# A change to a kernel

A Trainium2 kernel in raw Bass. Each change is traced through the code before it is run; then its result is given, and at the end why.

## The inputs

From the reference program:

~~~python
kernel_name = 'mk_gnn_resnorm_d4_gnn_r8_aa80c3'
~~~

The reference program's inputs, by name, type and shape:

~~~text
x: float32 [256, 768]
src: int32 [4352]
dst: int32 [4352]
edge_type_3: int32 [4352]
edge_type_34: int32 [4352]
L0_gnn_query_embs: float32 [8, 64, 768]
L0_gnn_W_rel1: float32 [3, 768, 768]
L0_gnn_W_root1: float32 [768, 768]
L0_gnn_b1: float32 [768]
L0_gnn_W_rel2: float32 [3, 768, 768]
L0_gnn_W_root2: float32 [768, 768]
L0_gnn_b2: float32 [768]
L0_gnn_Wg: float32 [768, 1536]
L0_gnn_bg: float32 [768]
L0_gnn_Wq: float32 [768, 1536]
L0_gnn_bq: float32 [768]
L1_gnn_W: float32 [768, 768]
L1_gnn_b: float32 [768]
L2_gnn_W1: float32 [3, 768, 768]
L2_gnn_q1: float32 [768, 4]
L2_gnn_k1: float32 [768, 4]
L2_gnn_b1: float32 [768]
L2_gnn_W2: float32 [3, 768, 768]
L2_gnn_q2: float32 [768, 1]
L2_gnn_k2: float32 [768, 1]
L2_gnn_b2: float32 [768]
L3_gnn_W_rel: float32 [34, 768, 768]
L3_gnn_W_root: float32 [768, 768]
L3_gnn_b_rgcn: float32 [768]
L3_gnn_W_gcn: float32 [768, 768]
L3_gnn_b_gcn: float32 [768]
~~~

## The kernel

This version passes the check below. Parts that the changes do not touch are left out, as marked.

~~~python
from contextlib import ExitStack
from itertools import product
import concourse.bass as bass
from concourse import mybir
P = 128
F32 = mybir.dt.float32
F32R = mybir.dt.float32r
BF16 = mybir.dt.bfloat16
I32 = mybir.dt.int32
ALU = mybir.AluOpType
ACT = mybir.ActivationFunctionType
AX = mybir.AxisListType
NODES, FEAT, EDGES = 256, 768, 4352
NT = NODES // P
KC = FEAT // P
# ... lines 16 to 22 left out
UNITS = NT * 3
UB = 2 * QUADS
STEPS = UNITS * UB
# ... lines 26 to 37 left out
R3, R34 = 3, 34
# ... lines 39 to 47 left out
def build(nc, A):
    with ExitStack() as ctx:
        def sb(name, shape, dt=F32):
            return ctx.enter_context(nc.sbuf_tensor(name, shape, dt))
        def sem(name):
            return ctx.enter_context(nc.semaphore(name))
        PS = ctx.enter_context(nc.psum_tensor("PS", [P, 8, 512], F32))
        at_w = (nc.sbuf_base + 63) // 64 * 64
        W = [sb(f"W{i}", [P, KC, FEAT]) for i in range(2)]
# ... lines 57 to 71 left out
        def put(name, shape, dt, at):
            return nc.alloc_sbuf_tensor_at(name, shape, dt, offset=base + int(at * 1024))
        MT = [put(f"MT{i}", [P, KC, NODES], F32, 6 * i) for i in range(2)]
        CNT = put("CNT", [P, R3, NT, NODES], F32, 12)
        NRM = put("NRM", [P, R3, NT, NODES], F32, 18)
        arena = put("arena", [P, 14848], F32, 41)
        selmem = put("selmem", [P, 3072], F32, 99)
# ... lines 79 to 87 left out
        qkR = put("qkR", [2 * HEADS1, R3 * NODES], F32, 36)
# ... lines 89 to 100 left out
        QH = [put(f"QH{h}", [P, UNITS, GATE_B, THIRD], F32R, 24 + 24 * h) for h in range(2)]
        SIGS, SIGP = (view(arena, 7936 + 1024 * i, 1024) for i in range(2))
        PRD = [view(arena, 9984 + 1024 * i, 1024) for i in range(2)] + [put(f"PRD{i}", [P, 1024], F32, 92 + 4 * i)[:] for i in (2, 3)]
        PRDP = [put(f"PRDP{i}", [P, 1024], F32, 4 * i)[:] for i in range(2)]
        QD = [view(arena, 12032 + 1024 * i, 1024) for i in range(2)]
        qiT, tanhT = put("qiT", [P, KC, NODES], F32, 100)[:], MT[0][:]
        alphaT = hqT = xT[:]
        qiN = hN
        qT = [MT[0], MT[1]]
        def tiles3(bank):
            return PS[:, bank:bank + 3, :].rearrange("p b n -> p (b n)").rearrange("p (t q f) -> p t q f", t=NT, q=3)
        def query_rows(part, t, j, h):
            return QH[h][HQ * part:HQ * part + HQ, 3 * t:3 * t + 3].rearrange("p q (c j) f -> p j c q f", j=2)[:, j]
        def query_sums(t, j, h):
            return tiles3(3 * t)[QLEN * j + HQ * h:QLEN * j + HQ * h + HQ]
# ... lines 116 to 121 stand in the diff
        XR = view(arena, 0, 4608).rearrange("p (r t f) -> p r t f", r=R3, t=NT)
        XT = view(arena, 4608, 4608).rearrange("p (r k n) -> p r k n", r=R3, k=KC)
        QKB = view(arena, 4608, 2 * FEAT)
        QKC = QKB.rearrange("p (f c) -> p c f", c=2)
        SEEN = [view(arena, 6144 + FEAT * i, FEAT) for i in range(4)]
        SC = [view(arena, 9216 + 768 * i, 768) for i in range(2)]
        EX = [view(arena, 10752 + 768 * i, 768) for i in range(2)]
        TS = [put(f"T{x}", [P, KC, NODES], F32R, 6 * i) for i, x in enumerate(("hi", "lo"))]
        WT = [[put(f"WT{x}{b}", [P, KC, THIRD], F32R, 12 + 12 * b + 6 * i) for b in range(2)] for i, x in enumerate(("hi", "lo"))]
        PT = [view(arena, 12288 + 768 * i, 768).rearrange("p (c n) -> p c n", c=R3 * NT) for i in range(2)]
        SEL = put("SEL", [P, QUADS, P], F32R, 96)
# ... lines 133 to 141 left out
        WS = [[put(f"W{x}{q}", [P, KC, HALF], F32R, 41 + 18 * q + 9 * i) for q in range(3)] for i, x in enumerate(("hi", "lo"))]
        MS = [[put(f"M{x}{b}", [P, KC, NODES], F32R, (95 if b else 0) + 6 * i) for b in range(2)] for i, x in enumerate(("hi", "lo"))]
        XS = [nc.alloc_sbuf_tensor_at(f"X{x}", [P, NT, FEAT], F32R, offset=at_h + 6144 * i) for i, x in enumerate(("hi", "lo"))]
        BB = put("BB", [P, NT * NODES], F32R, 12)
        CT = [put(f"CT{j}", [P, NODES], F32R, 14 + j) for j in range(2)]
        YS = [[put(f"Y{x}{b}", [P, HALF], F32R, 16 + 3 * b + 1.5 * i) for b in range(2)] for i, x in enumerate(("hi", "lo"))]
        OS = [put(f"OS{j}", [P, 2, NODES], BF16, 22 + j) for j in range(2)]
        OT = [put(f"OT{j}", [P, 2, P], BF16, 107 + 0.5 * j) for j in range(2)]
        SLB = put("SLB", [P, R34 * NODES], BF16, 24)
        COLS34 = 2 * R34
        PROW = put("PROW", [P, EC, P], BF16, 72)
        PCOL = put("PCOL", [P, EC, COLS34], BF16, 80.5)
        PVAL = put("PVAL", [P, EC, COLS34, 2], BF16, 100)
# ... lines 155 to 164 left out
        S1L = put("S1L", [P, EC, NODES], BF16, 24)
# ... lines 166 to 173 left out
        w_used = sem("w_used")
# ... lines 175 to 182 left out
        agg_done, mt_copied = sem("agg_done"), sem("mt_copied")
        q_done, qg_hi, qg_ready = sem("q_done"), sem("qg_hi"), sem("qg_ready")
        relu_done = sem("relu_done")
        hg_hi, hg_ready, hg_copied = sem("hg_hi"), sem("hg_ready"), sem("hg_copied")
        sums_done, attn_done, prod_done, red_done = sem("sums_done"), sem("attn_done"), sem("prod_done"), sem("red_done")
        pool_prod = sem("pool_prod")
        qi_copied, qi_turned, qiT_copied, tanh_done = sem("qi_copied"), sem("qi_turned"), sem("qiT_copied"), sem("tanh_done")
        alpha_done, gate_part, part_turned = sem("alpha_done"), sem("gate_part"), sem("part_turned")
        aq_summed = sem("aq_summed")
        relu_bias_in, xs1_hi, xs1_ready = sem("relu_bias_in"), sem("xs1_hi"), sem("xs1_ready")
        wr_hi, wr_ready, wr_used = sem("wr_hi"), sem("wr_ready"), sem("wr_used")
        hq_done, hq_copied, aq_done = sem("hq_done"), sem("hq_copied"), sem("aq_done")
        h_turned, hN_ready = sem("h_turned"), sem("hN_ready")
        var_ready, sd_ready, ln_done, x_turned, xT_ready = (sem(n) for n in ("var_ready", "sd_ready", "ln_done", "x_turned", "xT_ready"))
        gcn_scaled, gcn_sum = sem("gcn_scaled"), sem("gcn_sum")
        cn_turned, cn_copied = sem("cn_turned"), sem("cn_copied")
        rows_done, xT_dve, gcn_act, gcn_dve, evicted = (sem(n) for n in ("rows_done", "xT_dve", "gcn_act", "gcn_dve", "evicted"))
        wl_hi, wl_ready, wl_used = sem("wl_hi"), sem("wl_ready"), sem("wl_used")
        hs_hi, hs_ready, mt_hi = sem("hs_hi"), sem("hs_ready"), sem("mt_hi")
        wt_hi, wt_ready, wt_used, ts_ready = sem("wt_hi"), sem("wt_ready"), sem("wt_used"), sem("ts_ready")
        xr_copied, xr_turned, xrT_copied = sem("xr_copied"), sem("xr_turned"), sem("xrT_copied")
        qk_done, qkn_copied = sem("qk_done"), sem("qkn_copied")
        key_spread, score_done, max_ready, exp_done = sem("key_spread"), sem("score_done"), sem("max_ready"), sem("exp_done")
        p_ready, p_turned, pt_copied, att_sum, att_done = (sem(n) for n in ("p_ready", "p_turned", "pt_copied", "att_sum", "att_done"))
        elu_min, elu_exp = sem("elu_min"), sem("elu_exp")
        qkr_copied, rows_turned = sem("qkr_copied"), sem("rows_turned")
        qkb_in, row_half, qk_made = sem("qkb_in"), sem("row_half"), sem("qk_made")
        ts_hi, xrT_act = sem("ts_hi"), sem("xrT_act")
        def dve_turned(j):
            return j + 1 if j < 7 else j
        enc_done, bias_scaled, rel_done = sem("enc_done"), sem("bias_scaled"), sem("rel_done")
        run_ready, offs_done, d1_ready, c34_done, slots_ready, bad_ready, bad_summed, flag_ready = (
# ... lines 215 to 232 left out
        def _(sp):
            for i, n in enumerate(("src", "dst", "t3", "t34")):
# ... lines 235 to 238 left out
            for m, w in enumerate(stream):
                if m in (6, 13):
# ... lines 241 to 243 left out
                    else:
                        sp.wait_ge(wl_used, 3 * (R3 + 1))
                    for h in range(2):
                        queries(g, 0, h)
                if m in (9, 16):
                    g = m // 16
                    for u, h in product(range(1, UNITS), range(2)):
                        past = g * STEPS + (u - 1) * UB + (h + 1) * QUADS
# ... lines 252 to 256 left out
                elif m in (3, 4, 5, 6):
                    sp.wait_ge(wr_used, 3 * (m - 2))
                    sp.sem_inc(w_used, 1)
                else:
                    sp.wait_ge(w_used, m - 1)
                if m == 0:
                    for q in range(3):
                        cols = slice(q * THIRD, (q + 1) * THIRD)
                        sp.dma_start(W[0][:, :, cols], turned(w)[:, :, cols]).then_inc(w_in[0] if q == 2 else first_in[q], 16)
                else:
                    sp.dma_start(W[m % 2][:], turned(w)).then_inc(w_in[m % 2], 16)
            for n in range(2 * R34):
                r, q = divmod(n, 2)
                if n < 4:
                    if q == 0:
                        sp.wait_ge(w_used, FIRST34 - 1 + r)
                else:
                    sp.wait_ge(w_lo, n - 3)
                cols = slice(q * HALF, (q + 1) * HALF)
                sp.dma_start(W[(FIRST34 + r) % 2][:, :, cols], turned(A["L3_rel"][r])[:, :, cols]).then_inc(rel_w_in[r % 2][q], 16)
            m = FIRST34 + R34
            sp.wait_ge(w_lo, 2 * R34 - 2)
            sp.dma_start(W[m % 2][:], turned(A["L3_gcn"])).then_inc(w_in[m % 2], 16)
# ... lines 280 to 284 left out
        def _(pool):
# ... lines 286 to 317 left out
            nc.gpsimd.tensor_tensor(BG[32:33, :], biasN[32:33, 5, :], BG[32:33, :].bitcast(F32), ALU.subtract).then_inc(bg_ready, 1)
# ... lines 319 to 322 left out
            def third_lo_first(w):
                part = third_turned(WR[(1 + w // 3) % 2], w % 3)
                pool.wait_ge(wr_hi, w + 1)
                nc.gpsimd.tensor_tensor(part, third_turned(W[(1 + w // 3) % 2], w % 3), WH[(w + 1) % 3][:].bitcast(F32),
                                        ALU.subtract).then_inc(wr_ready, 1)
# ... lines 328 to 332 left out
            for i, n in enumerate(("b1", "b2", "bq")):
# ... lines 334 to 342 left out
            for i, n in enumerate(("b_gcn", "L1_b", "L2_b1", "L2_b2", "b_rgcn")):
                pool.dma_start(biasN[:, i, :], A[n].partition_broadcast(P)).then_inc(small_in, 16)
            for g in range(2):
                pool.wait_ge(hg_ready, GATE_B * (g + 1))
                pool.dma_start(QH[1][64:P], QH[0][64:P]).then_inc(hg_copied, 16)
                for c in range(2, STEPS, 4):
# ... lines 349 to 351 left out
                    pool.wait_ge(attn_done, g * STEPS + c + 1)
                    if k >= 2:
                        pool.wait_ge(red_done, g * STEPS + c - 7)
# ... lines 355 to 361 left out
        def _(pe):
            def weights(m):
# ... lines 364 to 367 left out
            def natural(bank, T, Wm, first=True, last=True, ready=None, tile_sem=None):
                for t in range(NT):
                    if t and tile_sem:
                        mm.then_inc(tile_sem, 1)
                    for h in range(2):
                        for k in range(KC):
                            if ready and t == h == 0 and k % 2 == 0:
                                ready(k // 2)
                            mm = pe.matmul(PS[:, bank + 2 * t + h, 0:HALF], T[:, k, t * P:(t + 1) * P],
                                           Wm[:, k, h * HALF:(h + 1) * HALF],
                                           start=first and k == 0, stop=last and k == KC - 1, skip_group_check=not first)
                return mm
            def turned_product(bank, T, Wm, first=True, last=True, between=None, ready=None, bank_sem=None):
                for m in range(KC):
                    if between and m:
                        between(m - 1)
                    for k in range(KC):
                        if ready and m == 0 and k % 2 == 0:
                            ready(k // 2)
                        mm = pe.matmul(PS[:, bank + m // 2, (m % 2) * NODES:(m % 2 + 1) * NODES], Wm[:, k, m * P:(m + 1) * P],
                                       T[:, k, :], start=first and k == 0 and m % 2 == 0,
                                       stop=last and k == KC - 1 and m % 2 == 1, skip_group_check=True)
# ... lines 390 to 425 left out
            def natural3(T, Wm, bank=0, first=False, last=False, tiles=range(NT), thirds=range(3), ready=None):
                for t in tiles:
                    for q in thirds:
                        at = 3 * t + q
                        out = PS[:, bank + at // 2, (at % 2) * THIRD:(at % 2 + 1) * THIRD]
                        for k in range(KC):
                            if ready and at == 0 and k % 2 == 0:
                                ready(k // 2)
                            mm = pe.matmul(out, T[:, k, t * P:(t + 1) * P], Wm[:, k, q * THIRD:(q + 1) * THIRD],
                                           start=first and k == 0 and at % 2 == 0,
                                           stop=last and k == KC - 1 and at % 2 == 1, skip_group_check=True)
                return mm
            def aggregate(n, x, nrm):
                for j in range(3):
                    if not isinstance(n, int) or n * 3 + j > 1:
                        pe.wait_ge(mt_copied, n * 3 + j - 1)
# ... lines 442 to 462 left out
            for u in range(2):
                for bank, at, f, n in ((0, 0, 0, 512), (1, 0, 512, 256), (1, 256, 0, 256), (2, 0, 256, 512)):
                    pe.matmul(PS[:, 3 * u + bank, at:at + n], ROWS2[:], BG[:, f:f + n], start=at == 0, stop=False,
                              skip_group_check=True)
            pe.wait_ge(q_in[0], 16)
            for q in range(3):
                pe.wait_ge(w_in[0] if q == 2 else first_in[q], 16)
                mm = natural3(qT[0], W[0], last=True, thirds=[q])
            mm.then_inc(q_done, 1)
            for c in range(EC):
                h, i = divmod(c, EHALF)
                pe.wait_ge(chunk_ready, c + 1)
                for s in range(NT):
                    mm = pe.matmul(PS[:, 6 + h, s * NODES:(s + 1) * NODES], S1[:, c, s * P:(s + 1) * P], E[1][:, c, :],
                                   start=i == 0 and s == 0, stop=i == EHALF - 1 and s == NT - 1, skip_group_check=True)
# ... lines 478 to 492 left out
            natural3(qT[1], W[0], bank=3, last=True, tiles=[0])
            spread_counts(2, CNT[:, 2], bank=7)
            natural3(qT[1], W[0], bank=3, last=True, tiles=[1]).then_inc(w_used, 1)
            pe.wait_ge(qg_ready, 4)
            def first_product(p):
                turn = 0
                T = (TS[0], xTR if p == 0 else TS[1])
                for q in range(3):
                    w = 3 * p + q
                    pe.wait_ge(wr_ready, w + 1)
                    Wq = (WH[(w + 1) % 3], third_turned(WR[(1 + p) % 2], q))
                    for ks in ((0, 1, 2, 3), (4, 5)) if q == 0 else (range(KC),):
                        for c in range(2):
                            for k in ks:
                                if q == 0 and c == 0 and k % 2 == 0:
                                    if p:
                                        pe.wait_ge(mt_copied, 3 * (p - 1) + k // 2 + 1)
                                    elif k == 0:
                                        pe.wait_ge(xs1_ready, 1)
                                for a, b in ((0, 0), (1, 0), (0, 1)):
                                    mm = pe.matmul(PS[:, q, c * NODES:(c + 1) * NODES], Wq[b][:, k, c, :], T[a][:, k, :],
                                                   start=p == 0 and k == 0 and a == b == 0 and c == 0,
                                                   stop=p == R3 and k == KC - 1 and b == 1 and c == 1, skip_group_check=True)
                            if q == 2 and c == 1:
                                continue
                            if p == R3 and (q or c):
# ... lines 519 to 543 stand in the diff
                if g == 0:
                    pe.wait_ge(x_in, 32)
                    first_product(0)
                else:
# ... lines 548 to 554 stand in the diff
                        pe.wait_ge(nrm_ready, R3)
                    n = g * R3 + r
                    aggregate(n, src, NRM[:, r])
                    if g == 0:
                        if r == R3 - 1:
                            look_up_slots(0)
                        first_product(r + 1)
                    else:
                        split_product(r + 1)
                    if n == 0:
                        pe.wait_ge(qg_ready, 8)
# ... lines 566 to 583 left out
                if g:
                    pe.wait_ge(w_used, m0 + 4)
                weights(m0 + 4)
                if g == 0:
                    pe.wait_ge(slot_found, EC)
                natural3(hT, W[(m0 + 4) % 2], bank=3, first=True, last=True,
                         ready=lambda j: pe.wait_ge(relu_done, 3 * g + j + 1)).then_inc(w_used, 1)
                if g == 0:
                    sort_edges()
                def sums(c):
                    u, h, i = c // UB, c // QUADS % 2, c % QUADS
                    if c >= 3:
                        if in_psum(c - 3):
                            pe.wait_ge(prod_done, by_dve(g * STEPS + c - 2))
                        else:
                            pe.wait_ge(attn_done, g * STEPS + c - 2)
# ... lines 600 to 607 left out
                def reduce(c):
                    u, i = divmod(c, UB)
                    if on_pool(c):
                        pe.wait_ge(pool_prod, by_pool(g * STEPS + c) + 1)
                        made = PRDP[by_pool(c) % 2]
                    else:
                        pe.wait_ge(prod_done, by_dve(g * STEPS + c) + 1)
# ... lines 615 to 620 left out
                    mm.then_inc(red_done, 1)
# ... lines 622 to 628 left out
                weights(m0 + 5)
                turned_product(0, hT, W[(m0 + 5) % 2], between=first_sums, bank_sem=hq_done).then_inc(w_used, 1)
# ... lines 631 to 636 left out
                for c in range(2, STEPS + 4, 2):
                    if c < STEPS:
# ... lines 639 to 643 left out
                    if c == STEPS:
                        pe.wait_ge(qi_copied, UNITS * (g + 1) - 1)
                        turn_sums(0)
                        turn_sums(1)
                weights(m0 + 6)
                Wq2 = W[(m0 + 6) % 2]
                def alpha_part(m, ks):
                    for k in ks:
                        mm = pe.matmul(PS[:, m // 2, (m % 2) * NODES:(m % 2 + 1) * NODES], Wq2[:, k, m * P:(m + 1) * P], qiT[:, k, :],
                                       start=k == 0 and m % 2 == 0, stop=k == KC - 1 and m % 2 == 1, skip_group_check=True)
                    return mm
                for j in range(2):
                    pe.wait_ge(qiT_copied, 3 * g + j + 1)
                    for m in range(2):
# ... lines 658 to 672 stand in the diff
                if g == 1:
                    keep_busy(18, 3)
                    pe.wait_ge(gate_part, 6)
                    turn_part(2).then_inc(part_turned, 1)
            def x_ready(n):
                def ready(j):
                    if j == 1:
                        pe.wait_ge(xT_dve, n - 1)
                    else:
                        pe.wait_ge(xT_ready, 2 * n - 3 + j // 2)
                return ready
# ... lines 684 to 690 left out
            def gcn_sums(n):
                for s in range(NT):
                    pe.wait_ge(gcn_scaled, 2 * n - 1 + s)
                    for k in range(KC):
                        mm = pe.matmul(PS[:, sums_bank(n) + k // 2, (k % 2) * NODES:(k % 2 + 1) * NODES], hN[:, s, k * P:(k + 1) * P], AI[:, s, :],
                                       start=s == 0 and k % 2 == 0, stop=s == NT - 1 and k % 2 == 1, skip_group_check=True)
# ... lines 697 to 707 left out
            weights(m)
            natural(4, hT, W[m % 2], ready=sums_ready(1), tile_sem=rows_done).then_inc(w_used, 1)
# ... lines 710 to 735 left out
            def rows(n, bank, after_second=None):
                for q in range(3):
# ... lines 738 to 741 left out
                    for t in range(NT):
                        at = 3 * t + q
                        for i, (k, (a, b)) in enumerate(product(range(KC), ((0, 0), (1, 0), (0, 1)))):
                            if n % R3 == 0 and at == 0 and i % 6 == 0:
                                pe.wait_ge(ts_ready, n + k // 2 + 1)
                            mm = pe.matmul(PS[:, bank + at // 2, (at % 2) * THIRD:(at % 2 + 1) * THIRD],
                                           TS[a][:, k, t * P:(t + 1) * P], WT[b][w % 2][:, k, :],
                                           start=i == 0 and at in (0, 3, 4), stop=i == 3 * KC - 1 and q == 2, skip_group_check=True)
# ... lines 750 to 756 left out
            for l, H in enumerate((HEADS1, 1)):
# ... lines 758 to 832 left out
            weights(m)
            natural(0, xT, W[m % 2], ready=x_ready(2)).then_inc(w_used, 1)
# ... lines 835 to 879 left out
            def scatter(w, last=False):
# ... lines 881 to 885 left out
                for t in range(NT):
                    for part in range(2):
                        mm = pe.matmul(PS[:, 2 * t + q, 0:HALF], CT[j][:, t * P:(t + 1) * P],
                                       YS[part][s % 2][:], start=False, stop=w >= 2 * R34 - 2 and part == 1,
                                       skip_group_check=True)
# ... lines 891 to 914 left out
            with pe.Else():
# ... lines 916 to 918 left out
                def relation(r, j, nxt=True, last=False):
# ... lines 920 to 925 left out
                    pe.wait_ge(mt_copied, (r + (2 * R3 + 1)) * 3)
                    for q in range(2):
                        pe.wait_ge(rel_w_in[j][q], (r - j) * 8 + 16)
                    mm = natural(0, MT[j], W[(FIRST34 + j) % 2], first=False, last=last)
                    mm.then_inc(rel_done, 1)
                    pe.wait_ge(rel_done, r + 3)
                    pe.sem_inc(w_lo, 2)
                pe.sem_inc(rel_done, 2)
# ... lines 934 to 939 left out
                pe.sem_inc(enc_done, 1)
# ... lines 941 to 944 left out
            natural(0, hT, W[m % 2], ready=sums_ready(2), tile_sem=rows_done).then_inc(w_used, 1)
        @block.scalar
        def _(act):
            def turned_out(bank):
                return PS[:, bank:bank + 3, :].rearrange("p b (k n) -> p (b k) n", k=2)
            def counts_copy(n, cnt, bank=4):
                act.wait_ge(cnt_summed, n + 1)
                nc.scalar.copy(cnt, PS[:, bank, :].rearrange("p (s n) -> p s n", s=NT)).then_inc(cnt_copied, 1)
            def mt_copy(n, buf):
                for j in range(3):
                    act.wait_ge(agg_done, n * 3 + (j + 1))
                    nc.scalar.copy(MT[buf][:, 2 * j:2 * j + 2, :], PS[:, 6 + j % 2, :].rearrange("p (k n) -> p k n", k=2)
                                   ).then_inc(mt_copied, 1)
            def third_hi_first(w):
# ... lines 959 to 963 left out
                nc.scalar.copy(WH[(w + 1) % 3][:], third_turned(W[m % 2], w % 3)).then_inc(wr_hi, 1)
            act.wait_ge(pool_step, ROWS2_SET)
            nc.scalar.copy(ROWS2[:], ROWS2F[:]).then_inc(bg_hi, 1)
            act.wait_ge(bg_in, 16)
            nc.scalar.copy(BG[:], biasN[0:33, 5, :]).then_inc(bg_hi, 1)
            for t in range(NT):
                act.wait_ge(q_done if t == 0 else w_used, 1)
                if t == 0:
                    third_hi_first(0)
                    third_hi_first(1)
                    act.wait_ge(x_in, 32)
                    nc.scalar.copy(TS[0][:], xT[:]).then_inc(xs1_hi, 1)
                for j, h in product(range(2), range(2)):
                    nc.scalar.copy(query_rows(0, t, j, h), query_sums(t, j, h)).then_inc(qg_hi, 1)
                if t == 0:
                    act.wait_ge(cnt_copied, 2)
                    counts_copy(2, CNT[:, 2], bank=6)
                    act.wait_ge(cnt_summed, R3)
                    third_hi_first(2)
            def third_hi_turned(w):
# ... lines 984 to 997 stand in the diff
                                act.wait_ge(agg_done, (R3 + p) * 3 + j + 1)
                                nc.scalar.copy(TS[0][:, 2 * j:2 * j + 2, :], PS[:, 6 + j % 2, :].rearrange("p (k n) -> p k n", k=2)
                                               ).then_inc(mt_hi, 1)
                        if p < R3:
                            third_hi_turned(3 * p + 4)
                for r in range(R3 if g == 0 else 0):
                    third_hi_first(3 * r + 3)
                    third_hi_first(3 * r + 4)
                    if r == R3 - 1:
                        act.wait_ge(deg_summed, 1)
                        nc.scalar.activation(dinv[:], PS[:, 5, 0:NT], ACT.Sqrt).then_inc(dinv_sd, 1)
                    for j in range(3):
                        act.wait_ge(agg_done, 3 * r + j + 1)
                        nc.scalar.copy(TS[0][:, 2 * j:2 * j + 2, :], PS[:, 6 + j % 2, :].rearrange("p (k n) -> p k n", k=2)
# ... lines 1012 to 1016 left out
                for j in range(3):
                    if g:
                        act.wait_ge(wl_used, 3 * R3 + j + 1)
# ... lines 1020 to 1025 left out
                act.wait_ge(w_used, 7 * g + 6)
                for b in range(GATE_B):
                    nc.scalar.copy(node_rows(0, b), tiles3(3)[32 * b:32 * b + 32]).then_inc(hg_hi, 1)
                def hq_copy(j):
                    nc.scalar.copy(hqT[:, 2 * j:2 * j + 2, :], PS[:, j, :].rearrange("p (k n) -> p k n", k=2)).then_inc(hq_copied, 1)
# ... lines 1031 to 1033 left out
                for c in range(STEPS):
                    if c == 2:
                        act.wait_ge(w_used, 7 * g + 7)
                        hq_copy(2)
                    act.wait_ge(sums_done, g * STEPS + c + 1)
                    sums = PS[:, at_banks(c):at_banks(c) + 2, :].rearrange("p b n -> p (b n)")
                    if in_psum(c):
                        out = sums
                    elif on_pool(c):
                        out = SIGP
                        if c >= 4:
                            act.wait_ge(pool_prod, by_pool(g * STEPS + c))
                    else:
                        out = SIGS
                        if c >= 4:
                            act.wait_ge(prod_done, by_dve(g * STEPS + c - 3))
                    nc.scalar.activation(out, sums, ACT.Sigmoid).then_inc(attn_done, 1)
                for j in range(3):
# ... lines 1052 to 1060 stand in the diff
                        ins = nc.scalar.activation(alphaT[:, m, :], hqT[:, m, :], ACT.Sigmoid, bias=biasT[:, 2, m:m + 1])
                    ins.then_inc(alpha_done, 1)
# ... lines 1063 to 1068 stand in the diff
            def turn_x(n):
                act.wait_ge(x_turned, n - 1)
                for j in (0, 2):
                    nc.scalar.copy(xT[:, 2 * j:2 * j + 2, :], PS[:, j, :].rearrange("p (k n) -> p k n", k=2)).then_inc(xT_ready, 1)
            def sums_out(n):
                for j in (0, 2):
                    act.wait_ge(gcn_sum, 3 * n - 2 + j)
                    nc.scalar.copy(hT[:, 2 * j:2 * j + 2, :], PS[:, sums_bank(n) + j, :].rearrange("p (k n) -> p k n", k=2)).then_inc(gcn_act, 1)
            act.wait_ge(cn_turned, 1)
            nc.scalar.copy(CN.rearrange("p t c -> p (t c)"), PS[:, 0:3, :].rearrange("p b n -> p (b n)")).then_inc(cn_copied, 1)
            norm_x(1)
            sums_out(1)
            def third_hi(w):
# ... lines 1082 to 1087 left out
                nc.scalar.copy(WT[0][w % 2][:], W[m % 2][:, :, q * THIRD:(q + 1) * THIRD]).then_inc(wt_hi, 1)
# ... lines 1089 to 1092 left out
            def turned_hi(bank):
                for i in range(3):
                    nc.scalar.copy(TS[0][:, 2 * i:2 * i + 2, :], PS[:, bank + i, :].rearrange("p (k n) -> p k n", k=2)
# ... lines 1096 to 1098 left out
            for l, H in enumerate((HEADS1, 1)):
                def rows_out(r):
                    act.wait_ge(wt_used, 3 * (l * R3 + r + 1))
                    nc.scalar.copy(XR[:, r].rearrange("p t f -> p (t f)"),
                                   PS[:, 3 * (r % 2):3 * (r % 2) + 3, :].rearrange("p b n -> p (b n)")).then_inc(xr_copied, 1)
                for r in range(R3):
                    for w in range(9 * l + 3 * r, 9 * l + 3 * r + 3):
# ... lines 1106 to 1109 left out
                        if w == 8:
                            act.wait_ge(xr_turned, 8)
                            nc.scalar.copy(XT[:, 2, 2:4, :], PS[:, 7, :].rearrange("p (k n) -> p k n", k=2)).then_inc(xrT_act, 1)
# ... lines 1113 to 1132 left out
                def turned_probs(u):
                    act.wait_ge(p_turned, u + 1)
                    nc.scalar.copy(PT[u % 2], PS[:, 6:8, :].rearrange("p b (c n) -> p (b c) n", c=4)[:, 0:R3 * NT, :]
# ... lines 1136 to 1156 left out
            def weight_hi(w):
# ... lines 1158 to 1163 left out
                nc.scalar.copy(WS[0][w % 3][:], W[(FIRST34 + r) % 2][:, :, q * HALF:(q + 1) * HALF]).then_inc(w_hi, 1)
            def counts_hi(p):
# ... lines 1166 to 1168 left out
                nc.scalar.copy(BB[:], PS[:, 7, :]).then_inc(bb_ready, 1)
            def sums_hi(p, i):
# ... lines 1171 to 1173 left out
                nc.scalar.copy(MS[0][p % 2][:, 2 * i:2 * i + 2, :], PS[:, 6 + i % 2, :].rearrange("p (k n) -> p k n", k=2)
# ... lines 1175 to 1186 left out
            with act.If(overflow < 1):
                nc.scalar.copy(XS[0][:], xN[:]).then_inc(xs_hi, 1)
# ... lines 1189 to 1223 left out
        def _(dve):
# ... lines 1225 to 1248 left out
            for h in range(2):
                dve.wait_ge(cnt_summed, h + 1)
                both = PS[:, 6 + h, :].rearrange("p (s n) -> p s n", s=NT)
                low, high = (CNT[:, 0], CNT[:, 1]) if h == 0 else (NRM[:, 1], NRM[:, 2])
                then(V.tensor_scalar(NRM[:, 0], both, STEP / 4, 1.0 / STEP, ALU.subtract, ALU.mult))
                then(V.tensor_scalar(high, NRM[:, 0], ROUND, ROUND, ALU.add, ALU.subtract))
                then(V.scalar_tensor_tensor(out=low, in0=high, scalar=-STEP, in1=both, op0=ALU.mult, op1=ALU.add))
                dve.sem_inc(half_read, 1)
# ... lines 1257 to 1264 left out
            def query_lo(t):
                for j, h in product(range(2), range(2)):
                    dve.wait_ge(qg_hi, 4 * t + 2 * j + h + 1)
                    V.tensor_tensor(query_rows(1, t, j, h), query_sums(t, j, h), query_rows(0, t, j, h).bitcast(F32),
                                    ALU.subtract).then_inc(qg_ready, 1)
            def sums_lo_first(r):
                for j in range(3):
                    dve.wait_ge(mt_hi, 3 * r + j + 1)
                    V.tensor_tensor(TS[1][:, 2 * j:2 * j + 2, :], PS[:, 6 + j % 2, :].rearrange("p (k n) -> p k n", k=2),
                                    TS[0][:, 2 * j:2 * j + 2, :].bitcast(F32), ALU.subtract).then_inc(mt_copied, 1)
# ... lines 1275 to 1278 left out
            V.tensor_tensor(xTR[:], xT[:], TS[0][:].bitcast(F32), ALU.subtract).then_inc(xs1_ready, 1)
# ... lines 1280 to 1333 left out
                    dve.wait_ge(rows_looked, c // 2 + 1)
                V.tensor_tensor_reduce(E[1][:, c, :], PS[:, 3 + c // 2 % 3, (c % 2) * NODES:(c % 2 + 1) * NODES], E[1][:, c, :],
                                       1.0, 0.0, ALU.mult, ALU.add, t34f[:, 2, c:c + 1]).then_inc(slot_found, 1)
            dve.wait_ge(slot_found, EC)
            V.tensor_tensor(PVAL[:, :, :, 0], PCOL[:], keyf[:, 0, :].unsqueeze(2).to_broadcast([P, EC, COLS34]), ALU.mult)
            V.tensor_tensor(PVAL[:, :, :, 1], PCOL[:], t34f[:, 2, :].unsqueeze(2).to_broadcast([P, EC, COLS34]), ALU.mult
                            ).then_inc(place_ready, 1)
            sv = SEL[:].rearrange("p i (j l) -> p (i j) l", j=4)
            for i in range(4):
                rows = slice(32 * i, 32 * i + 32)
                V.tensor_copy(sv[rows], ident[rows, rows].unsqueeze(1 if i < 2 else 2).to_broadcast([32, BN, HQ])
# ... lines 1345 to 1353 stand in the diff
                for b in range(GATE_B):
                    dve.wait_ge(hg_hi, GATE_B * g + b + 1)
                    V.tensor_tensor(node_rows(1, b), tiles3(3)[32 * b:32 * b + 32], node_rows(0, b).bitcast(F32),
                                    ALU.subtract).then_inc(hg_ready, 1)
                if g == 0:
                    dve.wait_ge(sort_done, 1)
                    V.tensor_copy(KS[:].rearrange("p a b -> p (a b)"), PS[:, 6, 0:2 * COLS34])
                    dve.wait_ge(tab_out, 16)
                qiU = qiN[:].rearrange("p t (q f) -> p (t q) f", q=3)
                def copy_sum(u):
                    dve.wait_ge(red_done, g * STEPS + UB * (u + 1))
                    V.tensor_copy(qiU[:, u, :], PS[:, 6 + u % 2, 0:THIRD]).then_inc(qi_copied, 1)
                for c in range(STEPS):
                    u, h, i = c // UB, c // QUADS % 2, c % QUADS
                    if on_pool(c):
                        continue
                    k = by_dve(c)
                    if i == 0:
                        dve.wait_ge(qd_in[h], 64 * (g * UNITS + u + 1))
                    dve.wait_ge(attn_done, g * STEPS + c + 1)
                    if k >= 4:
                        dve.wait_ge(red_done, g * STEPS + (k - 4) // 3 * 4 + (0, 1, 3)[(k - 4) % 3] + 1)
                    sig = PS[:, at_banks(c):at_banks(c) + 2, :].rearrange("p b n -> p (b n)") if in_psum(c) else SIGS
                    V.tensor_tensor(PRD[k % 4], sig, QD[h], ALU.mult).then_inc(prod_done, 1)
                    if u and c % UB == 9:
                        copy_sum(u - 1)
# ... lines 1380 to 1394 stand in the diff
                        dve.wait_ge(aq_done, 2 * g + j + 1)
                    else:
                        dve.wait_ge(w_used, 7 * g + 8)
                    V.tensor_tensor(hqT[:, ks], PS[:, j, :].rearrange("p (k n) -> p k n", k=2), hqT[:, ks], ALU.add
                                    ).then_inc(aq_summed, 1)
                    dve.wait_ge(alpha_done, 3 * g + j + 1)
# ... lines 1401 to 1408 stand in the diff
                    for t in range(NT):
                        V.tensor_copy(hN[:, t, 0:512], PS[:, 6 + t, :])
                    dve.wait_ge(part_turned, 2)
                    V.tensor_copy(hN[:, :, 512:FEAT], rest).then_inc(hN_ready, 1)
                else:
                    dve.wait_ge(part_turned, 3)
                    for t in range(NT):
                        then(V.tensor_tensor(xN[:, t, 0:512], PS[:, 6 + t, :], xN[:, t, 0:512], ALU.add))
                        V.bn_stats(stats[:, t, 0, :], xN[:, t, 0:HALF])
                    dve.wait_ge(part_turned, 4)
                    then(V.tensor_tensor(xN[:, :, 512:FEAT], rest, xN[:, :, 512:FEAT], ALU.add))
                    for t in range(NT):
                        ins = V.bn_stats(stats[:, t, 1, :], xN[:, t, HALF:FEAT])
                    then(ins)
# ... lines 1423 to 1429 stand in the diff
                                dve.wait_ge(mt_hi, 3 * (R3 + p) + j + 1)
                                V.tensor_tensor(TS[1][:, 2 * j:2 * j + 2, :], PS[:, 6 + j % 2, :].rearrange("p (k n) -> p k n", k=2),
                                                TS[0][:, 2 * j:2 * j + 2, :].bitcast(F32), ALU.subtract).then_inc(mt_copied, 1)
                        if p < R3:
                            third_lo_turned(3 * p + 4)
            def row_stats(t):
                for h in range(2):
                    ins = V.bn_stats(stats[:, t, h, :], xN[:, t, h * HALF:(h + 1) * HALF])
                then(ins)
            def normalise(n):
                for t in range(NT):
# ... lines 1441 to 1444 left out
                if n == 1:
                    dve.wait_ge(dinv_ready, 1)
                    then(V.tensor_tensor(scaled_rstd[:], rstd[:], dinv[:], ALU.mult))
                    for t in range(NT):
                        V.tensor_scalar(hN[:, t, :], xN[:, t, :], mv[:, t, 0:1], scaled_rstd[:, t:t + 1], ALU.subtract, ALU.mult
                                        ).then_inc(gcn_scaled, 1)
                for t in range(NT):
                    V.tensor_scalar(xN[:, t, :], xN[:, t, :], mv[:, t, 0:1], rstd[:, t:t + 1], ALU.subtract, ALU.mult).then_inc(ln_done, 1)
# ... lines 1453 to 1456 left out
            def gcn_out(n, bias):
                then(V.tensor_tensor(xN[:], xN[:], biasN[:, bias, :].unsqueeze(1).to_broadcast([P, NT, FEAT]), ALU.add))
                for t in range(NT):
                    if t == 0:
                        dve.wait_ge(rows_done, n)
                    else:
                        dve.wait_ge(w_used, 16 if n == 1 else FIRST34 + 1)
# ... lines 1464 to 1474 left out
            def third_lo(w):
                n, q = divmod(w, 3)
                dve.wait_ge(wt_hi, w + 1)
                V.tensor_tensor(WT[1][w % 2][:], W[n % 2][:, :, q * THIRD:(q + 1) * THIRD], WT[0][w % 2][:].bitcast(F32),
                                ALU.subtract).then_inc(wt_ready, 1)
                if q == 2:
                    dve.wait_ge(wt_ready, w + 1)
                    dve.sem_inc(w_used, 1)
            def rows_lo_turned(l):
                for i in range(3):
                    dve.wait_ge(ts_hi, 3 * l + i + 1)
                    V.tensor_tensor(TS[1][:, 2 * i:2 * i + 2, :], PS[:, 4 * l + i, :].rearrange("p (k n) -> p k n", k=2),
                                    TS[0][:, 2 * i:2 * i + 2, :].bitcast(F32), ALU.subtract).then_inc(ts_ready, 1)
# ... lines 1488 to 1493 left out
            for l, (H, bias) in enumerate(((HEADS1, 2), (1, 3))):
# ... lines 1495 to 1546 left out
                def head_out(u):
                    h, t = divmod(u, NT)
                    cols = slice(h * (FEAT // H), (h + 1) * (FEAT // H))
# ... lines 1550 to 1589 left out
            def weight_lo(w):
# ... lines 1591 to 1594 left out
                V.tensor_tensor(WS[1][w % 3][:], W[(FIRST34 + r) % 2][:, :, q * HALF:(q + 1) * HALF], WS[0][w % 3][:].bitcast(F32),
                                ALU.subtract).then_inc(w_lo, 1)
# ... lines 1597 to 1615 left out
            def sums_lo(p, i):
                dve.wait_ge(ms_hi, 3 * p + i + 1)
                V.tensor_tensor(MS[1][p % 2][:, 2 * i:2 * i + 2, :], PS[:, 6 + i % 2, :].rearrange("p (k n) -> p k n", k=2),
                                MS[0][p % 2][:, 2 * i:2 * i + 2, :].bitcast(F32), ALU.subtract).then_inc(ms_ready, 1)
            def rows_lo(w):
                p, s = divmod(w, 4)
                dve.wait_ge(y_hi, w + 1)
                V.scalar_tensor_tensor(out=YS[1][s % 2][:], in0=PS[:, 4 + s % 2, 0:HALF], scalar=rcs[:, p % 2, s // 2:s // 2 + 1],
                                       in1=YS[0][s % 2][:].bitcast(F32), op0=ALU.mult, op1=ALU.subtract).then_inc(y_ready, 1)
# ... lines 1625 to 1642 left out
            with dve.If(overflow < 1):
# ... lines 1644 to 1646 left out
                V.tensor_tensor(XS[1][:], xN[:], XS[0][:].bitcast(F32), ALU.subtract).then_inc(xs_ready, 1)
# ... lines 1648 to 1674 left out
            with dve.Else():
                onehot(S1L[:], keyf[:, 0, :]).then_inc(s1_ready, 1)
                onehot34(0, slice(0, 1), 1)
# ... lines 1678 to 1681 left out
                onehot34(R34 - 1, slice(R34 - 1, R34), 0)
                normalise34(R34 - 2, 0)
                normalise34(R34 - 1, 1)
            dve.wait_ge(w_used, FIRST34)
# ... lines 1686 to 1733 left out
~~~

## The check

Each version is built for the chip and then run in the instruction-level simulator with its race detector on. The run must end, and the outputs must be finite and agree with the reference within bounds. A version can fail by a data race, a semaphore race, a deadlock, NaN or inf, wrong values, a read of memory that it has not written, or a refusal by the build. The simulator fills memory that was never written with NaN and refuses most reads of bytes that still belong to an earlier tile.

## Change 1, to the kernel above

~~~diff
--- before.py
+++ after.py
@@ -116,6 +116,7 @@
         def node_rows(part, b):
             return QH[0][64 + BN * part:64 + BN * part + BN, :, b, :].rearrange("p (t q) f -> p t q f", t=NT)
         E = [put(f"E{i}", [P, EC, NODES], BF16, 72 + 17 * i)[:] for i in range(2)]
+        WL2 = [put(f"WL2{x}", [P, KC, 2, P], F32R, 48 + 6 * i) for i, x in enumerate(("hi", "lo"))]
         WL = [[put(f"WL{x}{b}", [P, KC, 2, P], F32R, 72 + 12 * b + 6 * i) for b in range(2)] for i, x in enumerate(("hi", "lo"))]
         def third_turned(Wm, q):
             return Wm[:].rearrange("p k (c f) -> p k c f", c=KC)[:, :, 2 * q:2 * q + 2, :]
@@ -519,25 +520,33 @@
                                 turn += 1
                                 look_up_slots(turn)
                     mm.then_inc(wr_used, 1)
-            def split_product(p, after_first=None):
+            def split_part(p, q, ks):
+                w = 3 * p + q
+                weights = WL2 if w == 2 else (WL[0][w % 2], WL[1][w % 2])
+                pe.wait_ge(wl_ready, w + 1)
+                for c in range(2):
+                    for k in ks:
+                        for a, b in ((0, 0), (1, 0), (0, 1)):
+                            mm = pe.matmul(PS[:, q, c * NODES:(c + 1) * NODES], weights[b][:, k, c, :], TS[a][:, k, :],
+                                           start=p == 0 and k == 0 and a == b == 0 and c == 0,
+                                           stop=p == R3 and k == KC - 1 and b == 1 and c == 1, skip_group_check=True)
+                return mm
+            def own_product(last_rows):
+                pe.wait_ge(hs_ready, 2)
+                split_part(0, 0, range(4))
+                split_part(0, 1, range(4))
+                pe.wait_ge(hs_ready, 3)
+                split_part(0, 0, (4, 5)).then_inc(wl_used, 1)
+                last_rows()
+                split_part(0, 1, (4, 5)).then_inc(wl_used, 1)
+                split_part(0, 2, range(KC)).then_inc(wl_used, 1)
+            def split_product(p):
                 for q in range(3):
-                    w = 3 * p + q
-                    pe.wait_ge(wl_ready, w + 1)
-                    for ks in ((0, 1, 2, 3), (4, 5)) if q == 0 else (range(KC),):
-                        for c in range(2):
-                            for k in ks:
-                                if q == 0 and c == 0 and k % 2 == 0:
-                                    if p == 0:
-                                        pe.wait_ge(hs_ready, k // 2 + 1)
-                                    else:
-                                        pe.wait_ge(mt_copied, 3 * (R3 + p - 1) + k // 2 + 1)
-                                for a, b in ((0, 0), (1, 0), (0, 1)):
-                                    mm = pe.matmul(PS[:, q, c * NODES:(c + 1) * NODES], WL[b][w % 2][:, k, c, :], TS[a][:, k, :],
-                                                   start=p == 0 and k == 0 and a == b == 0 and c == 0,
-                                                   stop=p == R3 and k == KC - 1 and b == 1 and c == 1, skip_group_check=True)
+                    for ks in ((0, 1), (2, 3), (4, 5)) if q == 0 else (range(KC),):
+                        if q == 0:
+                            pe.wait_ge(mt_copied, 3 * (R3 + p - 1) + ks[0] // 2 + 1)
+                        mm = split_part(p, q, ks)
                     mm.then_inc(wl_used, 1)
-                    if q == 0 and after_first:
-                        after_first()
             for g in range(2):
                 m0 = 1 + 7 * g
                 src = xN if g == 0 else hN
@@ -548,7 +557,7 @@
                     def last_part():
                         pe.wait_ge(gate_part, 3)
                         turn_part(2).then_inc(part_turned, 1)
-                    split_product(0, after_first=last_part)
+                    own_product(last_part)
                     pe.wait_ge(hN_ready, 1)
                 for r in range(R3):
                     if g == 0 and r == 0:
@@ -658,15 +667,16 @@
                         alpha_part(m, (2 * j, 2 * j + 1))
                 pe.wait_ge(qi_copied, UNITS * (g + 1))
                 turn_sums(2)
+                for m in (2, 3):
+                    alpha_part(m, range(4))
                 pe.wait_ge(qiT_copied, 3 * g + 3)
-                for m in range(2):
-                    mm = alpha_part(m, (4, 5))
-                mm.then_inc(aq_done, 1)
-                alpha_part(2, range(KC))
-                alpha_part(3, range(KC)).then_inc(aq_done, 1)
+                for j in range(2):
+                    for m in (2 * j, 2 * j + 1):
+                        mm = alpha_part(m, (4, 5))
+                    mm.then_inc(aq_done, 1)
+                alpha_part(4, range(KC))
                 pe.wait_ge(gate_part, 3 * g + 1)
                 turn_part(0)
-                alpha_part(4, range(KC))
                 alpha_part(5, range(KC)).then_inc(w_used, 1)
                 pe.wait_ge(gate_part, 3 * g + 2)
                 turn_part(1).then_inc(part_turned, 1)
@@ -984,14 +994,15 @@
                 m = 8 + w // 3
                 if w % 3 == 0:
                     act.wait_ge(w_in[m % 2], 16 * (m // 2 + 1))
-                if w >= 2:
+                if w > 2:
                     act.wait_ge(wl_used, w - 1)
-                nc.scalar.copy(WL[0][w % 2][:], third_turned(W[m % 2], w % 3)).then_inc(wl_hi, 1)
+                high = WL2[0] if w == 2 else WL[0][w % 2]
+                nc.scalar.copy(high[:], third_turned(W[m % 2], w % 3)).then_inc(wl_hi, 1)
             for g in range(2):
                 if g:
                     for p in range(R3 + 1):
                         for w in range(3 * p + 2, 3 * p + 4):
-                            if w < 3 * (R3 + 1):
+                            if 2 < w < 3 * (R3 + 1):
                                 third_hi_turned(w)
                         for j in range(3):
                             if p < R3:
@@ -1052,9 +1063,10 @@
                     act.wait_ge(qiT_copied, 3 * g + j + 1)
                     nc.scalar.activation(tanhT[:, 2 * j:2 * j + 2, :], PS[:, 4 + j, :].rearrange("p (k n) -> p k n", k=2), ACT.Tanh
                                          ).then_inc(tanh_done, 1)
-                if g == 0:
-                    third_hi_turned(0)
-                    third_hi_turned(1)
+                    if g == 0 and j == 1:
+                        act.wait_ge(red_done, STEPS)
+                        third_hi_turned(0)
+                        third_hi_turned(1)
                 for j in range(3):
                     act.wait_ge(aq_summed, 3 * g + j + 1)
                     for m in (2 * j, 2 * j + 1):
@@ -1063,6 +1075,8 @@
                     if g == 0:
                         act.wait_ge(gate_part, j + 1)
                         nc.scalar.copy(TS[0][:, 2 * j:2 * j + 2, :], hT[:, 2 * j:2 * j + 2, :]).then_inc(hs_hi, 1)
+                        if j == 0:
+                            third_hi_turned(2)
             def norm_x(n):
                 act.wait_ge(var_ready, n)
                 nc.scalar.activation(sd[:], mv[:, :, 1], ACT.Sqrt, bias=eps[:, 0:1]).then_inc(sd_ready, 1)
@@ -1345,9 +1359,10 @@
                               ).then_inc(sel_ready, 1)
             def third_lo_turned(w):
                 dve.wait_ge(wl_hi, w + 1)
-                V.tensor_tensor(WL[1][w % 2][:], third_turned(W[(8 + w // 3) % 2], w % 3), WL[0][w % 2][:].bitcast(F32),
+                high, low = (WL2[0], WL2[1]) if w == 2 else (WL[0][w % 2], WL[1][w % 2])
+                V.tensor_tensor(low[:], third_turned(W[(8 + w // 3) % 2], w % 3), high[:].bitcast(F32),
                                 ALU.subtract).then_inc(wl_ready, 1)
-                if w % 3 == 2:
+                if w % 3 == 2 and w > 2:
                     dve.wait_ge(wl_ready, w + 1)
                     dve.sem_inc(w_used, 1)
             for g in range(2):
@@ -1380,15 +1395,14 @@
                 for j in range(3):
                     if j == 2:
                         copy_sum(UNITS - 1)
+                        if g == 0:
+                            third_lo_turned(0)
                     dve.wait_ge(qi_turned, 3 * g + j + 1)
                     V.tensor_copy(qiT[:, 2 * j:2 * j + 2, :], PS[:, 4 + j, :].rearrange("p (k n) -> p k n", k=2)).then_inc(qiT_copied, 1)
                 for j in range(3):
                     ks = slice(2 * j, 2 * j + 2)
                     dve.wait_ge(tanh_done, 3 * g + j + 1)
                     then(V.tensor_tensor(tanhT[:, ks], tanhT[:, ks], hT[:, ks, :], ALU.subtract))
-                if g == 0:
-                    third_lo_turned(0)
-                    third_lo_turned(1)
                 for j in range(3):
                     ks = slice(2 * j, 2 * j + 2)
                     if j < 2:
@@ -1401,8 +1415,15 @@
                     then(V.tensor_tensor(tanhT[:, ks], tanhT[:, ks], alphaT[:, ks], ALU.mult))
                     V.tensor_tensor(hT[:, ks, :], hT[:, ks, :], tanhT[:, ks], ALU.add).then_inc(gate_part, 1)
                     if g == 0:
+                        if j == 0:
+                            third_lo_turned(1)
                         dve.wait_ge(hs_hi, j + 1)
                         V.tensor_tensor(TS[1][:, ks, :], hT[:, ks, :], TS[0][:, ks, :].bitcast(F32), ALU.subtract).then_inc(hs_ready, 1)
+                        if j == 1:
+                            third_lo_turned(2)
+                if g == 0:
+                    dve.wait_ge(wl_ready, 3)
+                    dve.sem_inc(w_used, 1)
                 rest = PS[:, 5, :].rearrange("p (t f) -> p t f", t=NT)
                 if g == 0:
                     dve.wait_ge(part_turned, 1)
@@ -1423,7 +1444,7 @@
                 if g == 0:
                     for p in range(R3 + 1):
                         for w in range(3 * p + 2, 3 * p + 4):
-                            if w < 3 * (R3 + 1):
+                            if 2 < w < 3 * (R3 + 1):
                                 third_lo_turned(w)
                         for j in range(3):
                             if p < R3:
~~~

### Trace

1. The hunks in order.
- Buffers: adds `WL2`, hi at 48 KiB and lo at 54 KiB, each `[P, KC, 2, P]` F32R.
- PE: splits `split_product` into `split_part`, `own_product` and `split_product`; PSUM banks 0-2, `wl_ready`, `hs_ready`, `wl_used`.
- PE call site: `own_product(last_part)`.
- PE alpha: reorders `alpha_part` on banks 0-2; `aq_done`.
- ACT: `third_hi_turned` sends w=2 to `WL2[0]`, and its `wl_used` wait starts at w=3; the loop skips w=2.
- ACT: parts 0 and 1 move into the tanh loop behind `red_done`; part 2 moves after the first `hs_hi`.
- DVE: `third_lo_turned` likewise; the `w_used` increment for weight 8 moves after the gate loop.
- DVE: lo parts 0, 1 and 2 are spread through the gate; its loop skips w=2.

2. Alpha order on PE. Banks are m // 2. In group 0 the four first k slices for m=2,3 read `qiT[:, 0:4]`, already covered by waits on `qiT_copied` up to 2. m=2, k=0 starts bank 1, and m=3 has no start. After `qiT_copied` 3, k=4,5 close m=0,1 and `aq_done` becomes 1, then m=2,3 and it becomes 2. DVE waits `aq_done` 1 for bank 0 and 2 for bank 1, and `w_used` 8 for bank 2. Could a DVE read of bank 0 meet a write? PE is in banks 1 and 2 by then, and bank 1 is read only after `aq_done` 2. This closes.

3. Deadlock among the weight parts? ACT at j=1 needs `qiT_copied` 2. DVE copies j=0,1 before `copy_sum` and `third_lo_turned(0)`, so ACT passes. `red_done` STEPS comes from PE's reductions, ahead of the turns. Weight 8 goes into W[0] once `w_used` is 7, given by the product with weight 6, so `w_in[0]` arrives. DVE's lo(0) needs `wl_hi` 1, satisfied without anything later from DVE. lo(1) needs `wl_hi` 2, which ACT gives before its alpha activations. lo(2) needs `wl_hi` 3, given after `hs_hi` 1, whose wait is `gate_part` 1. None of these waits depends on itself.

4. `own_product`. `hs_ready` 2 covers `TS` k=0..3; `wl_ready` 1 and 2 cover parts 0 and 1. Bank 0 starts at k=0, c=0, and bank 1 likewise. Their alpha values were read by DVE before `aq_summed` 2 and so before `gate_part` 2, which precedes `hs_ready` 2. `last_rows` waits for `gate_part` 3, and `hs_ready` 3 itself follows it. Bank 2 starts afterwards, when DVE has read its alpha sums. Each `wl_used` increment follows the last matmul of its part: 1, 2, 3.

5. Reuse of `WL`. Part 3 goes into slot 1, last used by part 1; ACT waits `wl_used` 2. Part 4 goes into slot 0, last used by part 0; ACT waits `wl_used` 3. Part 5 needs part 3's slot, and waits `wl_used` 4. The missing wait for w=2 matters only to its former slot 0. For W[0], DVE waits `wl_ready` 3 before `sem_inc(w_used, 1)`; each low part had waited on its high part, so both readers of W[0] are finished. The count becomes 9 after the alpha product's 8, because gate j=2 waits for 8. This closes too.

6. The scratch under slots 0 and 1. `WL[0][0]` covers 72..78 KiB, `WL[1][0]` 78..84, `WL[0][1]` 84..90 and `WL[1][1]` 90..96. The arena starts at 41, so `SIGS` is at 72..76, `SIGP` 76..80, arena `PRD` 80..88 and `QD` 88..96. ACT's `red_done` STEPS follows the products that read `SIGS`, `SIGP` and `QD`, and the reductions that read `PRD`. DVE writes lo(0) after `copy_sum(UNITS - 1)`, with the same count. No live scratch is hit.

7. What lives under `WL2`? Its size is 6 * 2 * 128 * 4 = 6144 bytes, so hi covers 48..54 KiB and lo 54..60, on all 128 partitions. `QH[h]` is at 24 + 24h with shape `[P, UNITS, GATE_B, THIRD]`. UNITS is NT * 3 = 6, GATE_B is 4 (rows `32 * b` span 128 partitions), THIRD is 256: 24576 bytes. `QH[1]` therefore covers 48..72, 4 KiB per unit. `WL2` covers its units 0, 1 and 2 exactly.

8. Is `QH[1]` dead between group 0 and group 1? Rows 64..127 are refilled per group by `pool.dma_start(QH[1][64:P], QH[0][64:P])`, after `hg_ready` 8 in group 1. Rows 0..63 are different: `query_rows(part, t, j, h)` names `QH[h][HQ * part:HQ * part + HQ, 3 * t:3 * t + 3]`, the hi and lo query projection. ACT writes it with `nc.scalar.copy(query_rows(0, t, j, h), query_sums(t, j, h))` in the opening `for t in range(NT)`, outside the `for g` loop; DVE's `query_lo` writes part 1 from the same sums, with `qg_ready` reaching 8.

9. Is the projection made again for group 1? Its weight is stream entry 0, multiplied before the group loop as `natural3(qT[0], W[0], ...)` and `natural3(qT[1], W[0], ...)`. Group 1 begins at m0 = 8 and takes weights 8..11 for relations, 12 for node rows, 13 and 14 for the gate. `q_done` is waited on as 1 only. The query sums in banks 0-5 are overwritten by `first_product` in banks 0-2 and node sums in bank 3 onward. The printed group loops of ACT and DVE refill only `node_rows`, and the pool DMA only partitions 64..127. The matmul lines inside `sums(c)` are left out, but its step index has h = `c // QUADS % 2` and the stored halves serve both groups' STEPS.

10. The effect. In group 0, `third_hi_turned(2)` writes `WL2[0]` after `gate_part` 1, and `third_lo_turned(2)` writes `WL2[1]`. Partitions 0..63 of `QH[1]`, units 0-2, then hold high and low parts of a relation weight. In group 1, steps with h=1 of u=0, 1 and 2 (units of t=0) add these to the node rows instead of queries 32..63. Their sigmoid is multiplied by correct `QD`, giving wrong `qiN` for node tile 0, then wrong tanh and alpha, and a wrong hT into every following layer.

11. Could this show as a race or as unwritten memory? The group 0 reads of `QH[1]` are ordered before the write through `red_done`. PE reads `WL2` in program order before group 1's sums, after waits covering both writers. The pool refill follows `hg_ready`, which follows the node product on PE. The bytes are written and finite in F32R. The clobber is ordered, hence silent.

12. Weighing. Alpha, bank, count and slot checks close. The placement of `WL2` over the persistent query half is met on every schedule. The remaining doubts are an unprinted refresh of these rows and how loose the bounds are; no printed semaphore or product supports a refresh. Forecast: the run ends with finite outputs that differ from the reference.

Verdict before the run: it gives wrong values (chance of passing: 12 in 100).

### Result

The version read memory that it had not written, or went out of bounds.

~~~text
RuntimeError: Attempt to read data for sbuf tensor QH1_68 (id: 57) accessed memory that's potentially conflicting with
  - WL2hi_76 (line 73, 
~~~

## Trying a fix

Steps 7 to 10 found it: `QH1_68` (id 57) is the tensor read, `WL2hi_76` the conflicting owner; the message is cut after "line 73,". Group 1 needs those rows. The high part needs dead bytes: `qiT`'s, after alpha; the low part can replace its weight, likely through `WR[0]`.

~~~diff
--- before.py
+++ after.py
@@ -117,5 +117,5 @@
             return QH[0][64 + BN * part:64 + BN * part + BN, :, b, :].rearrange("p (t q) f -> p t q f", t=NT)
         E = [put(f"E{i}", [P, EC, NODES], BF16, 72 + 17 * i)[:] for i in range(2)]
-        WL2 = [put(f"WL2{x}", [P, KC, 2, P], F32R, 48 + 6 * i) for i, x in enumerate(("hi", "lo"))]
+        WL2 = put("WL2hi", [P, KC, 2, P], F32R, 100)
         WL = [[put(f"WL{x}{b}", [P, KC, 2, P], F32R, 72 + 12 * b + 6 * i) for b in range(2)] for i, x in enumerate(("hi", "lo"))]
         def third_turned(Wm, q):
@@ -523,5 +523,5 @@
             def split_part(p, q, ks):
                 w = 3 * p + q
-                weights = WL2 if w == 2 else (WL[0][w % 2], WL[1][w % 2])
+                weights = (WL2, third_turned(WR[0], 2)) if w == 2 else (WL[0][w % 2], WL[1][w % 2])
                 pe.wait_ge(wl_ready, w + 1)
                 for c in range(2):
@@ -997,5 +997,5 @@
                 if w > 2:
                     act.wait_ge(wl_used, w - 1)
-                high = WL2[0] if w == 2 else WL[0][w % 2]
+                high = WL2 if w == 2 else WL[0][w % 2]
                 nc.scalar.copy(high[:], third_turned(W[m % 2], w % 3)).then_inc(wl_hi, 1)
             for g in range(2):
@@ -1077,4 +1077,5 @@
                         nc.scalar.copy(TS[0][:, 2 * j:2 * j + 2, :], hT[:, 2 * j:2 * j + 2, :]).then_inc(hs_hi, 1)
                         if j == 0:
+                            act.wait_ge(w_used, 8)
                             third_hi_turned(2)
             def norm_x(n):
@@ -1360,6 +1361,6 @@
             def third_lo_turned(w):
                 dve.wait_ge(wl_hi, w + 1)
-                high, low = (WL2[0], WL2[1]) if w == 2 else (WL[0][w % 2], WL[1][w % 2])
-                V.tensor_tensor(low[:], third_turned(W[(8 + w // 3) % 2], w % 3), high[:].bitcast(F32),
+                high, low = (WL2[:], third_turned(WR[0], 2)) if w == 2 else (WL[0][w % 2][:], WL[1][w % 2][:])
+                V.tensor_tensor(low, third_turned(W[(8 + w // 3) % 2], w % 3), high.bitcast(F32),
                                 ALU.subtract).then_inc(wl_ready, 1)
                 if w % 3 == 2 and w > 2:
@@ -1422,7 +1423,4 @@
                         if j == 1:
                             third_lo_turned(2)
-                if g == 0:
-                    dve.wait_ge(wl_ready, 3)
-                    dve.sem_inc(w_used, 1)
                 rest = PS[:, 5, :].rearrange("p (t f) -> p t f", t=NT)
                 if g == 0:
@@ -1432,4 +1430,6 @@
                     dve.wait_ge(part_turned, 2)
                     V.tensor_copy(hN[:, :, 512:FEAT], rest).then_inc(hN_ready, 1)
+                    dve.wait_ge(wl_used, 3)
+                    dve.sem_inc(w_used, 1)
                 else:
                     dve.wait_ge(part_turned, 3)
~~~

`QH[1]` is no longer touched. `WL2` takes 100 to 106 KiB after `w_used` 8, the last read of `qiT`; group 1's `PRD` comes later. `W[0]` is released only after `wl_used` 3, so weight 10 cannot overwrite the low part, and PE reaches that count without anything later from DVE. The risks are the unprinted `WR` alias and an unprinted user of those 6 KiB; a pass is likelier than not. Chance of passing: 77 in 100.

The patched version passed the check.

The run confirms that moving both parts off `QH[1]` cures the fault; the patched version was not run on a chip. The `WR[0]` placement was a guess at left-out lines; the pass shows it usable but tests no hunk alone. Against change 1, part 2's high copy waits for the whole alpha product, and `W[0]` is held until `wl_used` 3, so weight 10 may load only after that count.

## Why change 1 failed

The deciding rule is the check's own: most reads may not meet bytes that still belong to another tile, whatever the semaphores order. Before the change part 2 used slot 0 of `WL`, from 72 KiB up, after `wl_used` 1, so the query rows stayed untouched. By the code's addresses a chip would be harmed too: the queries are overwritten, and group 1 would gate with weight bytes (not run). The matmul lines of `sums(c)` are left out; that `QH[1]` is read after the overlay is shown by the message.

The trace in hindsight. Steps 7 to 10 reach the cause: the overlay, the lifetime and the missing refill all stand. Step 11 went wrong. It asked "Could this show as a race or as unwritten memory?", and closed on "The bytes are written and finite in F32R. The clobber is ordered, hence silent." It assumed that ordered, finite bytes are readable under any name, although the check refuses most reads of bytes that still belong to another tile, and `put` makes `QH1` and `WL2hi` separate tensors.

Step 12 and the verdict carry the same error: they forecast a run that ends with finite outputs, where the read is refused before any output can be compared. Step 10 names the overwritten rows rightly, but they hold parts of weight 8, which `own_product` takes with `p` 0; steps 9 and 10 wrongly count it as a relation's, though the relations are only three, 9 to 11. Step 3 puts all reductions "ahead of the turns", but `turn_sums(0)` and `turn_sums(1)` stand at `c == STEPS` and the loop makes one more trip, whose left-out lines can hold only the last reductions; no deadlock follows from it.

To carry over. When a new buffer is placed by offset over an existing one, list every partition range of the old tensor and find its last read over all loop trips. Where reads after the new buffer's write come with no rewrite of those bytes under the old name, this simulator refuses most of them even where semaphores order everything and the bytes are finite; by the addresses, a chip would return the new buffer's bytes.
